# A change to a kernel

A Trainium2 kernel in raw Bass. Each change is traced through the code before it is run; then its result is given, and at the end why.

## The inputs

From the reference program:

~~~python
kernel_name = 'mk_adaln_ffn_d2_seqx_r4_9f340e'
~~~

The reference program's inputs, by name, type and shape:

~~~text
x: float32 [4, 512, 512]
cond_1: float32 [4, 1]
itok_B_0_6: int32 [4]
L0_cond_Wq: float32 [512, 512]
L0_cond_Wk: float32 [512, 512]
L0_cond_Wv: float32 [512, 512]
L0_cond_Wo: float32 [512, 512]
L0_ffn_gate_weight: float32 [64, 512]
L0_ffn_inv_mapping: int32 [8, 8]
L0_ffn_mask_up_W: float32 [8, 512, 8]
L0_ffn_gate_W: float32 [8, 352, 512]
L0_ffn_gate_qa: float32 [8, 8, 8, 512]
L0_ffn_gate_qb: float32 [8, 8, 352, 8]
L0_ffn_gate_scale: float32 [8, 352]
L0_ffn_up_W: float32 [8, 352, 512]
L0_ffn_up_qa: float32 [8, 8, 8, 512]
L0_ffn_up_qb: float32 [8, 8, 352, 8]
L0_ffn_up_scale: float32 [8, 352]
L0_ffn_down_W: float32 [8, 512, 352]
L0_ffn_down_qa: float32 [8, 8, 8, 352]
L0_ffn_down_qb: float32 [8, 8, 512, 8]
L0_ffn_down_scale: float32 [8, 512]
L0_ffn_sh_gate_W: float32 [704, 512]
L0_ffn_sh_up_W: float32 [704, 512]
L0_ffn_sh_down_W: float32 [512, 704]
L1_cond_W: float32 [512, 512]
L1_cond_A: float32 [8, 16, 512]
L1_cond_Bm: float32 [8, 512, 16]
L1_cond_scalings: float32 [8]
L1_ffn_w_gate: float32 [1408, 512]
L1_ffn_w_up: float32 [1408, 512]
L1_ffn_w_down: float32 [512, 1408]
L1_ffn_up_reorder_index: int32 [512]
L1_ffn_down_reorder_index: int32 [1408]
~~~

## The kernel

This version passes the check below. Parts that the changes do not touch are left out, as marked.

~~~python
from contextlib import ExitStack
import concourse.bass as bass
from concourse import mybir
F32 = mybir.dt.float32
F32R = mybir.dt.float32r
BF16 = mybir.dt.bfloat16
U32 = mybir.dt.uint32
I32 = mybir.dt.int32
ALU = mybir.AluOpType
ACT = mybir.ActivationFunctionType
AX = mybir.AxisListType
P = 128
B, S, D = 4, 512, 512
T = B * S
KD = D // P
ST = S // P
HEADS, HD = 16, 32
HPT = P // HD
F, KR, R, I = 8, 8, 8, 352
LR = KR * R
E = F * KR
TOPK = 6
IT = [(0, 128), (128, 128), (256, 96)]
NEG = -1.0e30
L1I = 1408
L1T = L1I // P
NA, RANK = 8, 16
FP8_MAX = 448.0
CH = 4
CW = 512
def columns(cols):
    at, out = 0, {}
    for name, n in cols:
        out[name] = (at, at + n)
        at += n
    return out, at
AC, ACOLS = columns([("gate", KD * I), ("up", KD * I), ("qb", 2 * I), ("qscale", 2 * I)])
BC, BCOLS = columns([("down", 3 * D), ("dqa", 3 * 2 * LR), ("dqb", D), ("dscale", D)])
CC, CCOLS = columns([("mu", D), ("qa", KD * 2 * LR)])
# ... lines 40 to 45 stand in the diff
    ITEMS = ST + 2 * KD + KD + KD
    at = {"first": {("q", 0): 0, ("k", 0): 1}, "middle": {}, "end": {}}
    ending = [("t", -1)] + [("o", m) for m in range(KD)]
    rest = []
    for m in range(KD):
        rest += [("q", m + 1), ("k", m + 1)] if m < KD - 1 else []
        rest += [("t", m - 1)] if m else []
    rest += [("q", KD), ("k", KD)]
    values_ = [("v", m) for m in range(ST)]
    for stage, base, order in (("first", 2, values_ + rest), ("middle", 2 - len(ending), values_ + ending + rest),
                               ("end", -len(ending), ending)):
        at[stage].update({item: base + i for i, item in enumerate(order)})
    assert at["first"]["q", KD] == at["middle"]["q", KD] == ITEMS - len(ending) and ITEMS % 2 == 0
    with ExitStack() as ctx:
        def sb(name, shape, dt):
            return ctx.enter_context(nc.sbuf_tensor(name, shape, dt))
        def sem(name):
            return ctx.enter_context(nc.semaphore(name))
        g["mask"] = sb("mask", [P, P], BF16)
        w2 = {n: sb("w2_" + n, [P, 2, KD, D], F32R) for n in "qkvo"}
        xT2 = sb("xT2", [P, 2, KD, S], F32R)
        qk2 = sb("qk2", [P, 4, S], F32R)
        stacks = sb("stacks", [P, 2, 2, HPT, S], F32R)
        v2 = sb("v2", [P, ST, HEADS, 2, HD], F32R)
        probs = sb("probs", [P, PB, S], F32)
        probsT2 = sb("probsT2", [P, 2, 2, ST, P], F32R)
        attn = sb("attn", [P, 2, ST, P], F32)
        attnT2 = sb("attnT2", [P, 2, KD, S], F32R)
        negmax = sb("negmax", [P, 4], F32)
        rowsum = sb("rowsum", [P, 2, 2 * HPT], F32)
        rinv = sb("rinv", [P, 2, 2 * HPT], F32)
        cond = sb("cond", [P, B], F32)
        beta = sb("beta", [P, 1], F32)
        proj_ps = ctx.enter_context(nc.psum_tensor("proj_ps", [P, 2, 512], F32))
        score_ps = ctx.enter_context(nc.psum_tensor("score_ps", [P, 2, S], F32))
        turned_ps = ctx.enter_context(nc.psum_tensor("turned_ps", [P, 2, ST, P], F32))
        out_ps = ctx.enter_context(nc.psum_tensor("out_ps", [P, 2, 2 * HPT, 2, HD], F32))
        w_in = {n: sem("w_in_" + n) for n in "qkvo"}
        w_hi = sem("w_hi")
        w_split = sem("w_split")
        x_in = sem("x_in")
        x_hi = sem("x_hi")
        x_split = sem("x_split")
        cond_in = sem("cond_in")
        beta_done = sem("beta_done")
        stack_in = [sem(f"stack_in{s}") for s in range(2)]
        proj_full = sem("proj_full")
        proj_hi = sem("proj_hi")
        proj_done = sem("proj_done")
        score_full = sem("score_full")
        negmax_done = sem("negmax_done")
        score_done = sem("score_done")
        turned_full = sem("turned_full")
        turned_hi = sem("turned_hi")
        turned_done = sem("turned_done")
        value_done = sem("value_done")
        rinv_done = sem("rinv_done")
        out_sum = sem("out_sum")
        norm_done = sem("norm_done")
        block = ctx.enter_context(nc.Block())
        condT = g["condT"]
        def place(b, stage, item):
            return b * ITEMS + at[stage][item]
        def unit(u):
            m, i = divmod(u, GU)
            qt, j = divmod(i, HPT)
# ... lines 112 to 120 stand in the diff
            done = [item for item, k in pieces(i, last) if k == KD - 1]
            m, r = divmod(i, GU)
# ... lines 123 to 129 stand in the diff
        def _(sp):
            def load_x(b):
                if isinstance(b, int):
                    src = d["xT"][b, :, :].rearrange("(k p) n -> p k n", p=P)
                else:
                    src = d["xT"][bass.ds(b, 1), :, :].rearrange("a (k p) n -> p (a k) n", p=P)
                sp.dma_start(condT[:, :, bass.ds(b * S, S)], src).then_inc(x_in, 16)
            def load_w(n):
                sp.dma_start(w_raw[n], d["W" + n].rearrange("(k p) n -> p k n", p=P)).then_inc(w_in[n], 16)
            def stack(b, stage, m):
                s = m % 2
                sp.wait_ge(proj_done, place(b, stage, ("k", m)) + 3)
                for j in range(HPT):
                    rows = slice(j * HD, (j + 1) * HD)
                    for r, halves in enumerate((slice(0, 4, 2), slice(0, 4, 3), slice(1, 3, 1))):
                        sp.dma_start(stacks[r * HD:(r + 1) * HD, s, :, j, :].bitcast(F32),
                                     qk2[rows, halves, :].bitcast(F32)).then_inc(stack_in[s], 16)
            load_w("q")
            load_x(0)
            load_w("k")
            sp.dma_start(cond[:, :], d["cond"].to_broadcast([P, B])).then_inc(cond_in, 16)
            load_w("v")
            sp.wait_ge(x_split, KD)
            load_w("o")
            stack(0, "first", 0)
            def batch(b, stage, last):
                if not last:
                    if stage == "first":
                        sp.wait_ge(w_split, 3)
                    load_x(b + 1)
                for m in range(1, KD if last else KD + 1):
                    stack(b, stage, m)
            batch(0, "first", False)
            with sp.Fori(1, B - 1) as b:
                batch(b, "middle", False)
            batch(B - 1, "middle", True)
        @block.tensor
        def _(pe):
            def project(n, i, out, k):
                if n == "v":
                    a, x = (xT2[:, j, k, i * P:(i + 1) * P] for j in range(2)), (w2["v"][:, j, k, :] for j in range(2))
                else:
                    src = attnT2 if n == "o" else xT2
                    a = (w2[n][:, j, k, i * P:(i + 1) * P] for j in range(2))
                    x = (src[:, j, k, :] for j in range(2))
                (a_hi, a_lo), (x_hi_, x_lo) = a, x
                nc.tensor.matmul(out, a_hi, x_hi_, start=k == 0, stop=False)
                nc.tensor.matmul(out, a_hi, x_lo, start=False, stop=False)
                return nc.tensor.matmul(out, a_lo, x_hi_, start=False, stop=k == KD - 1)
            def bank(b, stage, item):
                pe.wait_ge(proj_done, place(b, stage, item) + 1)
                return proj_ps[:, at[stage][item] % 2, :]
            def whole(b, stage, item):
                n, i = item
                out = bank(b, stage, item)
                for k in range(KD):
                    op = project(n, i, out, k)
                op.then_inc(proj_full, 1)
            def turn(b, stage, m):
                pe.wait_ge(norm_done, (b * KD + (m + 1)) * 2 + 2)
                out = bank(b, stage, ("t", m))
                for q in range(ST):
                    op = nc.tensor.transpose(out[:, q * P:(q + 1) * P], attn[:, m % 2, q, :], g["ident"][:, :])
                op.then_inc(proj_full, 1)
            def outputs(b, stage):
                pe.wait_ge(proj_done, place(b, stage, ("t", -1)) + 3)
                for m in range(KD):
                    whole(b, stage, ("o", m))
            def scores(b, u):
                qt, m, j = unit(u)
                n = P * (qt + 1)
                if u % GU == 0:
                    pe.wait_ge(stack_in[m % 2], (b * (KD // 2) + (m // 2 + 1)) * STACKED)
                pe.wait_ge(score_done, b * UNITS + (u + 1))
                out, s = score_ps[:, u % 2, :], stacks[0:3 * HD, m % 2, :, j, :]
                nc.tensor.matmul(out[:, 0:n], s[:, 0, qt * P:(qt + 1) * P], s[:, 1, 0:n], start=True, stop=False)
                nc.tensor.matmul(out[:, n - P:n], g["identb"][:, :], g["mask"][:, :],
                                 start=False, stop=True).then_inc(score_full, 1)
            def turn_probs(b, u):
                qt = unit(u)[0]
                pe.wait_ge(score_done, b * UNITS + (u + 3))
                pe.wait_ge(turned_done, b * UNITS + (u + 1))
                for k in range(qt + 1):
                    op = nc.tensor.transpose(turned_ps[:, u % 2, k, :], probs[:, u % PB, k * P:(k + 1) * P],
                                             g["ident"][:, :])
                op.then_inc(turned_full, 1)
            def values(b, stage, u):
                qt, m, j = unit(u)
                pe.wait_ge(turned_done, b * UNITS + (u + 3))
                if u == 0:
                    pe.wait_ge(proj_done, place(b, stage, ("v", ST - 1)) + 3)
                if qt % 2 == 0 and j == 0:
                    pe.wait_ge(norm_done, b * (2 * KD) + (2 * m + qt // 2 + 1))
                out, h = out_ps[:, qt // 2, (qt % 2) * HPT + j, :, :], m * HPT + j
                for k in range(qt + 1):
                    hi, lo = (probsT2[:, u % 2, half, k, :] for half in range(2))
                    nc.tensor.matmul(out[:, :, :], hi, v2[:, k, h, :, :], start=k == 0, stop=False)
                    op = nc.tensor.matmul(out[:, 0, :], lo, v2[:, k, h, 0, :], start=False, stop=k == qt)
                op.then_inc(value_done, 1)
            pe.wait_ge(g["ident_done"], 4)
            pe.wait_ge(x_split, KD)
            for i, n in enumerate("qk"):
                pe.wait_ge(w_split, i + 1)
                whole(0, "first", (n, 0))
            pe.wait_ge(w_split, 3)
            def batch(b, stage, last):
                for m in range(ST):
                    whole(b, stage, ("v", m))
                if stage != "first":
                    turn(b, stage, -1)
                    outputs(b, stage)
# ... lines 241 to 247 stand in the diff
                            if item == ("q", KD):
                                pe.wait_ge(x_split, b * KD + 2 * KD)
                            bank(b, stage, item)
                        n, m = item
                        op = project(n, m % KD, proj_ps[:, at[stage][item] % 2, :], k)
                        if k == KD - 1:
                            op.then_inc(proj_full, 1)
                    for item in items(i, last):
                        if item[0] == "t":
                            turn(b, stage, item[1])
                    if 0 <= i - LAG_T < UNITS:
                        turn_probs(b, i - LAG_T)
            batch(0, "first", False)
            with pe.Fori(1, B - 1) as b:
                batch(b, "middle", False)
            batch(B - 1, "middle", True)
            turn(B, "end", -1)
            outputs(B, "end")
        @block.scalar
        def _(act):
            copy = nc.scalar.activation
            def split_w(n):
                act.wait_ge(w_in[n], 16)
                copy(w2[n][:, 0, :, :], w_raw[n], ACT.Copy).then_inc(w_hi, 1)
            def split_x(b, k):
                act.wait_ge(x_in, b * 16 + 16)
                copy(xT2[:, 0, k, :], condT[:, k, bass.ds(b * S, S)], ACT.Copy).then_inc(x_hi, 1)
            def high(b, stage, item):
                kind, m = item
                bank = proj_ps[:, at[stage][item] % 2, :]
                act.wait_ge(proj_full, place(b, stage, item) + 1)
                if kind in "qk" and m:
                    act.wait_ge(stack_in[(m - 1) % 2], (b * (KD // 2) + (m + 1) // 2) * STACKED)
                if kind == "q":
                    act.wait_ge(beta_done, b + (m // KD + 1))
                    op = copy(qk2[:, 0, :], bank, ACT.Copy, scale=beta[:, 0:1])
                elif kind == "k":
                    op = copy(qk2[:, 2, :], bank, ACT.Copy)
                elif kind == "v":
                    if stage != "first" and m == 0:
                        act.wait_ge(value_done, b * UNITS + 2)
                    op = copy(v2[:, m, :, 0, :], bank.rearrange("p (h d) -> p h d", h=HEADS), ACT.Copy)
                elif kind == "t":
                    op = copy(attnT2[:, 0, m % KD, :], bank, ACT.Copy)
                else:
                    op = copy(condT[:, m, bass.ds(b * S - S, S // 2)], bank[:, 0:S // 2], ACT.Copy)
                op.then_inc(proj_hi, 1)
            def exponentials(b, u):
                qt, m, j = unit(u)
                n, half, i = P * (qt + 1), qt // 2, (qt % 2) * HPT + j
                act.wait_ge(negmax_done, b * UNITS + (u + 1))
                act.wait_ge(turned_full, b * UNITS + (u + 1))
                if i == 0:
                    act.wait_ge(norm_done, b * (2 * KD) + (2 * m + half + 1))
                copy(probs[:, u % PB, 0:n], score_ps[:, u % 2, 0:n], ACT.Exp, bias=negmax[:, u % 4:u % 4 + 1],
                     accum_out=rowsum[:, half, i:i + 1]).then_inc(score_done, 1)
            def turned_high(b, u):
                n = unit(u)[0] + 1
                act.wait_ge(turned_full, b * UNITS + (u + 1 + PB))
                act.wait_ge(value_done, b * UNITS + (u + 1))
                copy(probsT2[:, u % 2, 0, 0:n, :], turned_ps[:, u % 2, 0:n, :], ACT.Copy).then_inc(turned_hi, 1)
            act.sem_inc(score_done, 2)
            split_w("q")
            for k in range(KD):
                split_x(0, k)
            split_w("k")
            high(0, "first", ("q", 0))
            split_w("v")
            high(0, "first", ("k", 0))
            split_w("o")
            def batch(b, stage, last):
                for m in range(ST):
                    high(b, stage, ("v", m))
                if stage != "first":
                    for item in ending:
                        high(b, stage, item)
# ... lines 324 to 330 stand in the diff
                    if i in X_STEPS and not last:
                        act.wait_ge(proj_full, place(b, stage, ("k", KD - 1)) + 1)
                        split_x(b + 1, X_STEPS.index(i))
            batch(0, "first", False)
            with act.Fori(1, B - 1) as b:
                batch(b, "middle", False)
            batch(B - 1, "middle", True)
            for item in ending:
                high(B, "end", item)
        @block.gpsimd
        def _(pool):
            def split_x(b):
                for k in range(KD):
                    pool.wait_ge(x_hi, b * KD + (k + 1))
                    nc.gpsimd.tensor_tensor(xT2[:, 1, k, :], condT[:, k, bass.ds(b * S, S)],
                                            xT2[:, 0, k, :].bitcast(F32), ALU.subtract).then_inc(x_split, 1)
            make_constants(nc, pool, g)
            split_x(0)
            with pool.Fori(1, B) as b:
                split_x(b)
        @block.vector
        def _(dve):
            tt = nc.vector.tensor_tensor
            dve.sem_inc(proj_done, 2)
            dve.sem_inc(turned_full, PB)
            dve.sem_inc(turned_done, 2)
            dve.sem_inc(value_done, 2)
            dve.sem_inc(norm_done, 2)
            def split_w(i, n):
                dve.wait_ge(w_hi, i + 1)
                tt(w2[n][:, 1, :, :], w_raw[n], w2[n][:, 0, :, :].bitcast(F32),
                   ALU.subtract).then_inc(w_split, 1)
            def set_beta(b):
                nc.vector.tensor_scalar(beta[:, :], cond[:, bass.ds(b, 1)], 4.0, float(HD) ** -0.5, ALU.min, ALU.mult
                                        ).then_inc(beta_done, 1)
            def low(b, stage, item):
                kind, m = item
                n = place(b, stage, item)
                bank = proj_ps[:, at[stage][item] % 2, :]
                if kind == "q":
                    if m == KD:
                        dve.wait_ge(proj_done, n + 2)
                        set_beta(b + 1)
                    dve.wait_ge(beta_done, b + (m // KD + 1))
                dve.wait_ge(proj_hi, n + 1)
                if kind == "q":
                    op = nc.vector.scalar_tensor_tensor(qk2[:, 1, :], bank, beta[:, 0:1],
                                                        qk2[:, 0, :].bitcast(F32), ALU.mult, ALU.subtract)
                elif kind == "k":
                    op = tt(qk2[:, 3, :], bank, qk2[:, 2, :].bitcast(F32), ALU.subtract)
                elif kind == "v":
                    op = tt(v2[:, m, :, 1, :], bank.rearrange("p (h d) -> p h d", h=HEADS),
                            v2[:, m, :, 0, :].bitcast(F32), ALU.subtract)
                elif kind == "t":
                    op = tt(attnT2[:, 1, m % KD, :], bank, attnT2[:, 0, m % KD, :].bitcast(F32), ALU.subtract)
                else:
                    op = nc.vector.tensor_copy(condT[:, m, bass.ds(b * S - S // 2, S // 2)], bank[:, S // 2:S])
                op.then_inc(proj_done, 1)
            def maxima(b, u):
                n = P * (unit(u)[0] + 1)
                dve.wait_ge(score_full, b * UNITS + (u + 1))
                nc.vector.tensor_reduce(negmax[:, u % 4:u % 4 + 1], score_ps[:, u % 2, 0:n], AX.X, ALU.max, negate=True
                                        ).then_inc(negmax_done, 1)
            def turned_low(b, u):
                n = unit(u)[0] + 1
                dve.wait_ge(turned_hi, b * UNITS + (u + 1))
                tt(probsT2[:, u % 2, 1, 0:n, :], turned_ps[:, u % 2, 0:n, :], probsT2[:, u % 2, 0, 0:n, :].bitcast(F32),
                   ALU.subtract).then_inc(turned_done, 1)
            def normalise(b, u):
                qt, m, _ = unit(u)
                half = qt // 2
                at_ = b * (2 * KD) + (2 * m + half + 1)
                dve.wait_ge(norm_done, at_)
                dve.wait_ge(value_done, b * UNITS + (u + 3))
                nc.vector.reciprocal(rinv[:, half, :], rowsum[:, half, :]).then_inc(rinv_done, 1)
                dst = attn[:, m % 2, 2 * half:2 * half + 2, :].rearrange("p q (j d) -> p (q j) d", d=HD)
                nc.vector.tensor_reduce(dst, out_ps[:, half, :, :, :].rearrange("p i v d -> p i d v"), AX.X, ALU.add
                                        ).then_inc(out_sum, 1)
                dve.wait_ge(rinv_done, at_)
                dve.wait_ge(out_sum, at_)
                tt(dst, dst, rinv[:, half, :].unsqueeze(2).to_broadcast([P, 2 * HPT, HD]), ALU.mult
                   ).then_inc(norm_done, 1)
            split_w(0, "q")
            dve.wait_ge(cond_in, 16)
            set_beta(0)
            split_w(1, "k")
            low(0, "first", ("q", 0))
            split_w(2, "v")
            low(0, "first", ("k", 0))
            split_w(3, "o")
            def batch(b, stage, last):
                for m in range(ST):
                    low(b, stage, ("v", m))
                if stage != "first":
                    for item in ending:
                        low(b, stage, item)
# ... lines 427 to 437 stand in the diff
                batch(b, "middle", False)
            batch(B - 1, "middle", True)
            for item in ending:
                low(B, "end", item)
def make_constants(nc, pool, g):
    tiles = (g["ident"], g["identb"], g["mask"])
    for m in tiles:
        nc.gpsimd.memset(m[:, :], 0.0).then_inc(g["blank_done"], 1)
    pool.wait_ge(g["blank_done"], len(tiles))
    for m in tiles[:2]:
        nc.gpsimd.affine_select(out=m[:, :], in_=m[:, :], compare_op=ALU.not_equal, fill=1.0, base=0,
                                pattern=[[-1, P]], channel_multiplier=1).then_inc(g["ident_done"], 1)
    nc.gpsimd.affine_select(out=g["mask"][:, :], in_=g["mask"][:, :], compare_op=ALU.is_ge, fill=NEG, base=0,
                            pattern=[[-1, P]], channel_multiplier=1).then_inc(g["ident_done"], 2)
def experts(nc, d, g):
    STEP = 5
    SHARED = 2
    NS = SHARED * CH
    GT = CW // P
    with ExitStack() as ctx:
        def sb(name, shape, dt):
            return ctx.enter_context(nc.sbuf_tensor(name, shape, dt))
        def sem(name):
            return ctx.enter_context(nc.semaphore(name))
        condT, x1T = g["condT"], g["x1T"]
        raw_ab = sb("raw_ab", [P, ACOLS], F32)
        raw_c = sb("raw_c", [P, CCOLS], F32)
        gate2 = sb("gate2", [P, 2, KD, I], F32R)
        up2 = sb("up2", [P, 2, KD, I], F32R)
        down2 = sb("down2", [P, 2, 3, D], F32R)
        mu2 = sb("mu2", [P, D], F32R)
        qa2 = sb("qa2", [P, 2, KD, 2 * LR], F32R)
        qb2 = sb("qb2", [P, 2, 2, I], F32R)
        dqa2 = sb("dqa2", [P, 2, 3, 2 * LR], F32R)
        dqb2 = sb("dqb2", [P, 2, D], F32R)
        mu_mask = sb("mu_mask", [P, 2], F32)
        mult_w = sb("mult_w", [P, 4, CW], F32)
        slot_w = mult_w[:, 0:2, :]
        gate_w = mult_w[:, 2:4, :]
        slot2 = sb("slot2", [P, CW], F32R)
        xe32 = sb("xe32", [P, 2, CW], F32)
        xe2 = sb("xe2", [P, 2, 2, KD, CW], F32R)
        sg = sb("sg", [P, 2, CW], F32)
        hid2 = sb("hid2", [P, 2, 3, CW], F32R)
        low32 = sb("low32", [P, CW], F32)
        lowg = sb("lowg", [P, CW], F32R)
        lowu = sb("lowu", [P, CW], F32R)
        dlow2 = sb("dlow2", [P, CW], F32R)
        wide = ctx.enter_context(nc.psum_tensor("wide", [P, 2, 2, CW], F32))
        xe_ps = ctx.enter_context(nc.psum_tensor("xe_ps", [P, 2, CW], F32))
        low_ps = ctx.enter_context(nc.psum_tensor("low_ps", [P, CW], F32))
        dlow_ps = ctx.enter_context(nc.psum_tensor("dlow_ps", [P, CW], F32))
        x_res_in = sem("x_res_in")
        router_in = sem("router_in")
        wa_in = sem("wa_in")
        wb_in = sem("wb_in")
        wc_in = sem("wc_in")
        slot_in = [sem(f"slot_in{s}") for s in range(2)]
        gu_hi = sem("gu_hi")
        gu_split = sem("gu_split")
        qb_scaled = sem("qb_scaled")
        qb_hi = sem("qb_hi")
        qb_split = sem("qb_split")
        dn_hi = sem("dn_hi")
        dn_split = sem("dn_split")
        dqb_scaled = sem("dqb_scaled")
        dl_hi = sem("dl_hi")
        dl_split = sem("dl_split")
        early_hi = sem("early_hi")
        qa_split = sem("qa_split")
        mu_rest = sem("mu_rest")
        mu_split = sem("mu_split")
        slot_hi = sem("slot_hi")
        slot_split = sem("slot_split")
        xe_full = sem("xe_full")
        xe_sum = sem("xe_sum")
        xe_hi = sem("xe_hi")
        xe_split = sem("xe_split")
        low_full = sem("low_full")
        low_sum = sem("low_sum")
# ... lines 518 to 1590 left out
def kernel(**x):
# ... lines 1592 to 1594 left out
    a = {k: np.asarray(v) for k, v in x.items()}
# ... lines 1596 to 1644 left out
    arrays = {"in_" + k: np.ascontiguousarray(v) for k, v in arrays.items()}
    nc = bacc.Bacc("TRN2", target_bir_lowering=False, num_devices=1)
    d = {k[3:]: nc.dram_tensor(k, v.shape, mybir.dt.from_np(v.dtype), kind="ExternalInput").ap()
         for k, v in arrays.items()}
# ... lines 1649 to 1654 left out
~~~

## The check

Each version is built for the chip and then run in the instruction-level simulator with its race detector on. The run must end, and the outputs must be finite and agree with the reference within bounds. A version can fail by a data race, a semaphore race, a deadlock, NaN or inf, wrong values, a read of memory that it has not written, or a refusal by the build. The simulator fills memory that was never written with NaN and refuses most reads of bytes that still belong to an earlier tile.

## Change 1, to the kernel above

~~~diff
--- before.py
+++ after.py
@@ -40,6 +40,7 @@
 def attend(nc, d, g):
     GU = ST * HPT
     UNITS = KD * GU
+    LAG_H = 1
     LAG_T, LAG_L, LAG_V = 2, 3, 4
     STACKED = 3 * HPT * 16
     PB = 4
@@ -112,9 +113,9 @@
             return qt, m, j
         def pieces(i, last):
             m, r = divmod(i, GU)
-            if m < KD - 1 and r < 2 * KD:
+            if 0 <= m < KD - 1 and r < 2 * KD:
                 return [(("qk"[r // KD], m + 1), r % KD)]
-            if m == KD and not last:
+            if m == KD and r < KD and not last:
                 return [(("qk"[j // KD], KD), j % KD) for j in (2 * r, 2 * r + 1)]
             return []
         def items(i, last):
@@ -123,7 +124,7 @@
             if 1 <= m < KD and r == 2 * KD + 1:
                 done.append(("t", m - 1))
             return done
-        STEPS = UNITS + LAG_V
+        STEPS = UNITS + LAG_V + 1
         X_STEPS = [(KD - 2) * GU + 2 * KD + 1 + 2 * k for k in range(KD)]
         w_raw = {n: condT[:, :, s * S:(s + 1) * S] for n, s in (("q", 1), ("k", 2), ("v", 3), ("o", 0))}
         @block.sync
@@ -241,7 +242,7 @@
                 for i in range(STEPS):
                     if i < UNITS:
                         scores(b, i)
-                    if i >= LAG_V:
+                    if 0 <= i - LAG_V < UNITS:
                         values(b, stage, i - LAG_V)
                     for item, k in pieces(i, last):
                         if k == 0:
@@ -324,7 +325,7 @@
                 for i in range(STEPS):
                     if i < UNITS:
                         exponentials(b, i)
-                    for item in items(i, last):
+                    for item in items(i - LAG_H, last):
                         high(b, stage, item)
                     if 0 <= i - LAG_T < UNITS:
                         turned_high(b, i - LAG_T)
@@ -427,11 +428,11 @@
                 for i in range(STEPS):
                     if i < UNITS:
                         maxima(b, i)
-                    for item in items(i, last):
+                    for item in items(i - LAG_H - 1, last):
                         low(b, stage, item)
                     if 0 <= i - LAG_L < UNITS:
                         turned_low(b, i - LAG_L)
-                    if i >= LAG_V and (i - LAG_V) % (2 * HPT) == 2 * HPT - 1:
+                    if 0 <= i - LAG_V < UNITS and (i - LAG_V) % (2 * HPT) == 2 * HPT - 1:
                         normalise(b, i - LAG_V)
             batch(0, "first", False)
             with dve.Fori(1, B - 1) as b:
~~~

### Trace

1. The hunks, in order.
   - Hunk 1 adds `LAG_H = 1`.
   - Hunk 2 guards `pieces` with `0 <= m` and `r < KD`.
   - Hunk 3 sets `STEPS = UNITS + LAG_V + 1`.
   - Hunk 4 bounds `values` on PE to `0 <= i - LAG_V < UNITS`.
   - Hunk 5 makes ACT run `high` for `items(i - LAG_H, last)`, which touches `proj_ps`, `qk2`, `attnT2` and `proj_hi`.
   - Hunk 6 makes DVE run `low` for `items(i - LAG_H - 1, last)`, which touches `proj_ps`, `qk2`, `attnT2`, `beta` and `proj_done`. It also bounds `normalise`.

2. Constants. `HPT = 128 // 32 = 4`, `GU = 16`, `UNITS = 64`, and `ITEMS = 4 + 8 + 4 + 4 = 20`. `ending` has 5 items. STEPS was 68 and is now 69, so `range(STEPS)` gives i = 0..68.
   Positions in "first": q0 0, k0 1, v0..v3 2..5, q1 6, k1 7, q2 8, k2 9, t0 10, q3 11, k3 12, t1 13, t2 14, q4 15, k4 16.
   In "middle": v0..v3 are -3..0, t-1 is 1, o0..o3 are 2..5, and the rest match. So batch 1 has v0 at 17, v3 at 20, t-1 at 21 and o0 at 22.

3. Can negative arguments to `items` misfire? At i = 0 ACT asks for `items(-1)` and DVE for `items(-2)`. `divmod(-1, 16)` is (-1, 15) and `divmod(-2, 16)` is (-1, 14). `if 0 <= m < KD - 1` rejects both, `m == KD` is false, and `1 <= m < KD` is false. Both lists are empty.

4. Does the extra step index badly? At i = 68, m = 4 and r = 4. Without the guard, j = 8 would give `"qk"[2]`; `r < KD` returns []. On PE, `values` gets u = 64 and is skipped. `normalise` at u = 64 is skipped too; its last trip is u = 63 at i = 67, so it still runs 8 times per batch.

5. Early trips. PE finishes q1 at i = 3 and k1 at i = 7. ACT does them at i = 4 and 8, DVE at i = 5 and 9. PE asks for bank 8 (q2) at i = 16 with `proj_done >= 9`, meaning positions 0..6 plus the 2 preset. Position 6 is lowered at DVE step 5, so this is ready well before.

6. Middle trip. t0 is issued by PE at i = 25, needing `norm_done >= 4` (the preset 2 plus the `normalise` calls at i = 11 and 19). ACT takes t0 at 26, DVE at 27. DVE's `low` waits `proj_hi`, raised one ACT step earlier, and that step needs only DVE's `maxima` of that earlier step. No cycle forms from the shift itself.
   `qk2` overwrites remain held by `act.wait_ge(stack_in[(m - 1) % 2], ...)`.

7. Last trips of a batch that is not last. q4 takes pieces at i = 64 and 65, k4 at i = 66 and 67 (j = 6, 7, with k = 3 closing at 67). PE issues both.
   ACT: q4 at i = 66, k4 at i = 68. Both fit.
   DVE: q4 at i = 67. k4 needs `i - 2 == 67`, that is i = 69. Does the loop reach it? `range(69)` ends at 68, where DVE asks for `items(66)`; there j = 4, 5 give k = 0, 1, nothing complete. So `low(b, stage, ("k", KD))` is never issued for batch 0, and no other printed line issues it.

8. Count `proj_done` from there. At the end of batch 0 the preset 2 plus positions 0..15 give 18; the full count would be 19.
   Batch 1 on PE: v0 (place 17) waits for 18, which is met. ACT raises `proj_hi` to 18 for v0 (k4 was 17), DVE lowers v0, giving 19. v1 waits for 19, met; then 20 and 21 for v2 and v3, and after v3's low the value is 22. So the v projections go through with only one bank of slack.

9. Is there a race in that stretch? v1 overwrites bank 0, last read by ACT for k4. DVE's v0 `low` waits `proj_hi >= 18`, which follows ACT's k4 copy, and PE waits on the increment after that, so it is ordered.
   SP's `stack(0, "first", 4)` waits for 16 + 3 = 19, which v0's low supplies instead of k4's. It then reads `qk2[:, 3, :]` still holding k3's low half. That is a stale value, but ordered, since all these increments come from DVE. The Trainium skill's PSUM page describes the DVE queue as strict FIFO, and each increment here is attached to the instruction's completion.

10. Next on PE is `turn(1, "middle", -1)`: `norm_done >= 10` (2 + 8) is met, and the bank wait for place 21 is 22, which is met. ACT and DVE finish t-1, and `proj_done` becomes 23.
    Then `outputs` waits `place(b, stage, ("t", -1)) + 3` = 21 + 3 = 24. Who can raise it to 24? DVE's next item is o0, whose `low` waits `proj_hi >= 23`; ACT's `high` for o0 waits `proj_full >= 23`; PE raises that only after `outputs` passes its wait. The value stays at 23, and the three engines wait on each other.

11. Could another increment rescue it? `proj_done` is raised only in `low` and by the one `sem_inc(proj_done, 2)` at start. DVE reaches later items only after o0. Nothing rescues it.

12. Remaining places. `set_beta(1)` at q4 waits `proj_done >= 17`, which is positions 0..14 and was met in batch 0. `X_STEPS` 41..47 follow k3's PE step 39. No operand shape or memory changed, and no buffer was added.

13. Weighing. The missing `low` of k4 is certain on every schedule. It leaves a stale low half of k first, yet the run cannot reach an output comparison, because batch 1 stalls at `outputs` with 23 against 24. No race precedes it in the printed lines. The forecast is a hang.

Verdict before the run: it deadlocks (chance of passing: 3 in 100).

### Result

The version deadlocked.

~~~text
DeadlockException: Deadlock detected!
simulate(): machine quiescent with 5 timeline(s) still parked — deadlock:
  Core 0: DVE waits for ACT, ACT waits for PE, PE waits for DVE.
  The program has branches, so an instruction said to be still to come may never run.
  Core 0: DVE is stuck at I-15095 (FusedRegOps, just before kernel.py:388): proj_hi (Sem116) is 22 and must be >= 23. ACT I-4306 (Activation, kernel.py:290) adds 1 on each pass of its loop, and ACT is stuck in that loop at I-15077; 42 more instructions would add to it.
  Core 0: ACT is stuck at I-15077 (FusedRegOps, just before kernel.py:294): proj_full (Sem115) is 22 and must be >= 23. PE I-1353 (Matmult, kernel.py:179) adds 1 on each pass of its loop, and PE is stuck in that loop at I-1415; 42 more instructions would add to it.
  Core 0: PE is stuck at I-1415 (RegisterAlu, just before kernel.py:177): proj_done (Sem117) is 23 and must be >= 24. DVE I-5917 (TensorTensor, kernel.py:383) adds 1 on each pass of its loop, and DVE is stuck in that loop at I-15095; 41 more instructions would add to it.
  Core 0: SP is stuck at I-149 (DMACopy, kernel.py:146): proj_done (Sem117) is 23 and must be >= 30. DVE I-5917 (TensorTensor, kernel.py:383) adds 1 on each pass of its loop, and DVE is stuck in that loop at I-15095; 41 more instructions would add to it.
  Core 0: PL is stuck at I-15090 (FusedRegOps, just before kernel.py:346): x_hi (Sem109) is 8 and must be >= 9. ACT I-4776 (Activation, kernel.py:275) would add 1, but comes 248 instructions after I-15077, where ACT is stuck; 3 more instructions would add to it.
~~~

## Trying a fix

Step 7 found the fault and step 10 the stall: PE stands at `proj_done` 23 against 24, DVE at `proj_hi` 22 against 23, ACT at `proj_full` 22 against 23. A repair must give DVE step 69, where `low` takes `("k", KD)`; `STEPS` does so for every batch.

~~~diff
--- before.py
+++ after.py
@@ -125,5 +125,5 @@
                 done.append(("t", m - 1))
             return done
-        STEPS = UNITS + LAG_V + 1
+        STEPS = UNITS + LAG_V + LAG_H + 1
         X_STEPS = [(KD - 2) * GU + 2 * KD + 1 + 2 * k for k in range(KD)]
         w_raw = {n: condT[:, :, s * S:(s + 1) * S] for n, s in (("q", 1), ("k", 2), ("v", 3), ("o", 0))}
~~~

With `STEPS` at 70, DVE asks for `items(67)` at step 69 and lowers k4, so `proj_done` closes batch 0 at 19 and `outputs` later finds its 24. ACT's `items(68)` and PE's `pieces(69)` are empty, and the unit calls are bounded. The main risk is q4: ACT step 66 waits for the `set_beta` of DVE step 67, but DVE needs only ACT step 65 to get there. A race hidden by the stall remains possible, though none shows. Chance of passing: 93 in 100.

The patched version passed the check.

The run passes once step 69 brings in the missing `low`, and the check found no other race or wrong value in it; the patched version was not run on a chip. A further trip is not the only repair, as the try has it: a `low` of k4 issued after the loop, before the next batch, would supply the same increment. The patch cures the fault and keeps both lags and all guards. The one extra trip adds no work beyond that `low`. The bound is large enough only while `LAG_V` is at least `KD`, since k4 closes at `UNITS + KD - 1`; here the two are equal.

## Why change 1 failed

A stage delayed by some lag needs a trip count above the last item's index plus that lag, or its remaining items issued after the loop. A wait for a count also needs that many increments. Both rules come from the code: `low` carries the only `proj_done` increment of an item, and `place` numbers the items on across batches.

Before the change `low` used `items(i, last)`, so i = 67 lay inside the 68 trips. The same instruction streams and counts would hang a chip (not run there).

The trace in hindsight. The forecast was right, and the run of the patched version bears it out. Steps 7, 8 and 10 decided it, and they hold. The stale low half of k in step 9 comes from the same omitted item. The patched version issues that `low`, so it does not have this stale read; the stale value itself was not observed in the run. The claim in step 13 that no race comes first agrees with a run that ended in deadlock.

To carry over. When a stage of a software-pipelined loop is given a larger lag, check that the last item's index plus that stage's lag still falls inside the trip count or that the item is issued after the loop, and recount the semaphore carried into the next batch.
